# A change to a kernel

A Trainium2 kernel in raw Bass. Each change is traced through the code before it is run; then its result is given, and at the end why.

## The inputs

From the reference program:

~~~python
kernel_name = 'mk_macaron_d1_jaxref_r8_d97eaf'
_drawn_inputs = setup_inputs
def setup_inputs(seed: int=0):
    np.random.seed(seed)
    _w = jnp.asarray
    def _L0_attn_setup():
        import jax, jax.numpy as jnp
        import numpy as np
        HIDDEN = 128
        TILE = 128
        key = jax.random.key(seed)
        ks = jax.random.split(key, 9)
        B, S, D = (2, 512, HIDDEN)
        s = 1.0 / np.sqrt(D)
        return {'batch': jax.random.normal(ks[0], (B, S, D), jnp.float32), 'Wq': jax.random.normal(ks[1], (D, D), jnp.float32) * s, 'bq': jax.random.normal(ks[2], (D,), jnp.float32) * 0.01, 'Wk': jax.random.normal(ks[3], (D, D), jnp.float32) * s, 'bk': jax.random.normal(ks[4], (D,), jnp.float32) * 0.01, 'Wv': jax.random.normal(ks[5], (D, D), jnp.float32) * s, 'bv': jax.random.normal(ks[6], (D,), jnp.float32) * 0.01, 'Wo': jax.random.normal(ks[7], (D, D), jnp.float32) * s, 'bo': jax.random.normal(ks[8], (D,), jnp.float32) * 0.01}
    _L0_attn_in = _L0_attn_setup()
    def _L0_ffn_setup():
        import jax, jax.numpy as jnp
        import numpy as np
        TOP_K = 2
        E = 8
        D = 128
        F = 256
        B, S = (2, 128)
        key = jax.random.key(seed)
        ks = jax.random.split(key, 8)
        sc = 0.02
        return {'x_bsD': jax.random.normal(ks[0], (B, S, D), dtype=jnp.float32), 'router_DE': jax.random.normal(ks[1], (D, E), dtype=jnp.float32) * sc, 'w_in_shared_FD': jax.random.normal(ks[2], (F, D), dtype=jnp.float32) * sc, 'w_out_shared_DF': jax.random.normal(ks[3], (D, F), dtype=jnp.float32) * sc, 'w_swiglu_FD': jax.random.normal(ks[4], (F, D), dtype=jnp.float32) * sc, 'w_in_eDF': jax.random.normal(ks[5], (E, D, F), dtype=jnp.float32) * sc, 'w_swiglu_eDF': jax.random.normal(ks[6], (E, D, F), dtype=jnp.float32) * sc, 'w_out_eFD': jax.random.normal(ks[7], (E, F, D), dtype=jnp.float32) * sc}
    _L0_ffn_in = _L0_ffn_setup()
    _d = {'L0_attn_batch': _L0_attn_in['batch'], 'L0_attn_Wq': _L0_attn_in['Wq'], 'L0_attn_bq': _L0_attn_in['bq'], 'L0_attn_Wk': _L0_attn_in['Wk'], 'L0_attn_bk': _L0_attn_in['bk'], 'L0_attn_Wv': _L0_attn_in['Wv'], 'L0_attn_bv': _L0_attn_in['bv'], 'L0_attn_Wo': _L0_attn_in['Wo'], 'L0_attn_bo': _L0_attn_in['bo'], 'L0_ffn_router_DE': _L0_ffn_in['router_DE'], 'L0_ffn_w_in_shared_FD': _L0_ffn_in['w_in_shared_FD'], 'L0_ffn_w_out_shared_DF': _L0_ffn_in['w_out_shared_DF'], 'L0_ffn_w_swiglu_FD': _L0_ffn_in['w_swiglu_FD'], 'L0_ffn_w_in_eDF': _L0_ffn_in['w_in_eDF'], 'L0_ffn_w_swiglu_eDF': _L0_ffn_in['w_swiglu_eDF'], 'L0_ffn_w_out_eFD': _L0_ffn_in['w_out_eFD']}
    _x0 = _d['L0_attn_batch']
    _d['L0_attn_batch'] = jax.random.normal(jax.random.fold_in(jax.random.key(seed), 1), (16, 512, 128), dtype=_x0.dtype)
    del _x0
    return _d
def setup_inputs(seed=0):
    import zlib
    import numpy as np
    out = dict(_drawn_inputs(seed))
    spreads = {}
    factors = {'L0_attn_bq': 8.0,
     'L0_attn_bk': 8.0,
     'L0_attn_bv': 5.242,
     'L0_attn_bo': 5.433,
     'L0_ffn_router_DE': 8.0,
     'L0_ffn_w_in_shared_FD': 6.836,
     'L0_ffn_w_out_shared_DF': 6.76,
     'L0_ffn_w_swiglu_FD': 6.826,
     'L0_ffn_w_in_eDF': 8.0,
     'L0_ffn_w_swiglu_eDF': 8.0,
     'L0_ffn_w_out_eFD': 8.0}
    for name, (base, spread) in spreads.items():
        noise = np.random.default_rng([zlib.crc32(name.encode()), seed]).standard_normal(out[name].shape)
        drawn = base * np.exp(spread * noise) if base else spread * noise
        out[name] = jnp.asarray(drawn.astype(out[name].dtype))
    for name, factor in factors.items():
        out[name] = (out[name] * factor).astype(out[name].dtype)
    return out
~~~

## The kernel

This version passes the check below. Parts that the changes do not touch are left out, as marked.

~~~python
from contextlib import ExitStack
import concourse.bass as bass
from concourse import mybir
F32 = mybir.dt.float32
F32R = mybir.dt.float32r
BF16 = mybir.dt.bfloat16
I32 = mybir.dt.int32
U32 = mybir.dt.uint32
ACT = mybir.ActivationFunctionType
ALU = mybir.AluOpType
AXX = mybir.AxisListType.X
P = 128
BT = 4
TOPK = 2
# ... lines 15 to 32 left out
        self.before = self.base + self.n
# ... lines 34 to 37 left out
class At:
    def __init__(self, i, buf, uses, total):
        self.i, self.buf, self.uses = i, buf, uses
        self.live = not isinstance(i, int) or 0 <= i < total
# ... lines 42 to 57 left out
def due(count):
    return not isinstance(count, int) or count > 0
def macaron(nc, batch, wq, bq, wk, bk, wv, bv, wo, bo, router, w_in_sh, w_out_sh, w_sw_sh,
            w_in_e, w_sw_e, w_out_e, out):
    B, S, D = batch.shape
# ... lines 63 to 65 left out
    NB = T // BT
# ... lines 67 to 69 left out
    assert D == P and S == W and FC == 2 and E == 8
    CAP = N + P
    SLOTS = 8
    NT = -(-(TOPK * T + E - 1) // SLOTS) * SLOTS
    DUMMY = 8
    assert NT - TOPK * T <= DUMMY
    ROW = D + 1
    PADS = TOPK * N
    SCALE = float(D) ** -0.5
# ... lines 79 to 81 left out
    results = nc.dram_tensor("results", [PADS + (E + DUMMY) * P, D], F32).ap()
    results_t = results[0:PADS, :].rearrange("(k t p) d -> p k t d", k=TOPK, p=P)
    with ExitStack() as ctx:
# ... lines 85 to 91 left out
        X = sb("X", [P, T, D])
# ... lines 93 to 97 left out
        WOE = sb("WOE", [P, E * FC * D])
        SHH = sb("SHH", [P, 2 * F], F32R)
        SHL = sb("SHL", [P, 2 * F], F32R)
        WOS = sb("WOS", [P, FC, D])
        WT4 = sb("WT4", [P, 4, D])
# ... lines 103 to 105 left out
        bias_row = sb("bias_row", [1, 2, D])
        one_row = sb("one_row", [1, P])
        ident = sb("ident", [P, P])
        before = sb("before", [P, P], BF16)
# ... lines 110 to 112 left out
        dest = sb("dest", [P, TOPK, T], I32)
# ... lines 114 to 127 left out
        XN = sb("XN", [P, 2, BT, D])
# ... lines 129 to 136 left out
        TNH = sb("TNH", [P, 2, BT, TOPK])
        GATE = sb("GATE", [P, 2, BT, TOPK])
        HOT = sb("HOT", [P, BT, TOPK, E])
        HOTB = sb("HOTB", [P, BT, E], BF16)
        RANK = sb("RANK", [P, BT, E])
        PICK = sb("PICK", [P, BT, TOPK, E])
        POS = sb("POS", [P, 2, BT, TOPK], U32)
        PAY = sb("PAY", [P, 2, TOPK, BT, ROW])
# ... lines 145 to 155 left out
        YO = view(SLOTS * ROW, SLOTS, D)
        SSG = view(0, FC, W)
        SHH_T = view(FC * W, 2, FC * W)
        AN = view(0, BT, D)
# ... lines 160 to 170 left out
        Y2 = sb("Y2", [P, 2, TOPK, BT, D])
        big = sb("big", [P, 2, BT, W])
        V = sb("V", [P, 2, G, D])
# ... lines 174 to 179 left out
        vec = sem("vector_steps")
        act_s = sem("scalar_steps")
        pool_s = sem("pool_steps")
        k = dict((n, sem(n)) for n in (
            "weights_loaded small_loaded prep_transposed prep_read consts table_done pads_written "
            "normed xt_turned xt_copied xt_split scored topped tanh_done picked ranked "
            "rank_read gate_done pay0 pay1 placed up0 up1 silu0 silu1 hid0 hid1 down shared_added "
# ... lines 187 to 192 left out
        scattered = sems("scattered", 2)
# ... lines 194 to 198 left out
        def pool_carry(pool, which, n):
            if due(n):
# ... lines 201 to 213 left out
        wst = view(0, 6, D)
# ... lines 215 to 219 left out
        with nc.Block() as block:
# ... lines 221 to 234 left out
            def _(act):
# ... lines 236 to 240 left out
                for n, w in enumerate((wq, wk, wv, wo)):
                    act.dma_start(XN[:, 0, n, :], w).then_inc(small, 16)
# ... lines 243 to 250 left out
            def _(pool):
# ... lines 252 to 263 left out
                pool.tensor_copy(pad_rows[:, :, D:D + 1].bitcast(I32), ints[:, 0:E].unsqueeze(2)).then_inc(k["consts"], 1)
                st.did(pool.iota(dest[:, :, :], pattern=[[N, TOPK], [P, T]], base=0, channel_multiplier=1))
# ... lines 266 to 280 left out
                st.did(pool.tensor_copy(pad_rows[:, :, D:D + 1].bitcast(I32), ints[:, 0:E].unsqueeze(2)))
                st.settle()
            @block.tensor
            def _(pe):
# ... lines 285 to 288 left out
                for n in range(4):
                    pe.transpose(chunk(bank[1], n), XN[:, 0, n, :], ident[:, :])
# ... lines 291 to 306 left out
        def dve_table(dve, st, ffn):
# ... lines 308 to 318 left out
            st.did(dve.tensor_tensor(tee[:, :, :], upto[:, :, :], tiles.unsqueeze(1).to_broadcast([1, E, E]), ALU.mult))
# ... lines 320 to 323 left out
            st.did(dve.tensor_tensor(tbl, tile_no[:, :].unsqueeze(2).to_broadcast([1, NT, E]),
                                     ends.unsqueeze(1).to_broadcast([1, NT, E]), ALU.is_ge))
# ... lines 326 to 329 left out
            st.did(dve.tensor_tensor(tbl, tbl, tiles.unsqueeze(1).to_broadcast([1, NT, E]), ALU.mult))
            st.settle()
            st.did(dve.tensor_reduce(gone, tbl, AXX, ALU.add))
            st.did(dve.tensor_scalar(expert_of[:, :], ex, float(E - 1), None, ALU.min))
            st.settle()
            st.did(dve.tensor_tensor(row, tile_no[:, :], gone, ALU.subtract))
            st.did(dve.tensor_scalar(ex, ex, float(CAP), None, ALU.mult))
            st.settle()
            st.did(dve.scalar_tensor_tensor(out=row_of[:, :], in0=row, scalar=float(P), in1=ex,
                                            op0=ALU.mult, op1=ALU.add))
            st.signals(dve.tensor_copy(next_row[:, :], region[:, :]), k["table_done"], ffn + 1)
            st.settle()
        def xt_bank(done):
            return bank[3 if done else 0]
        def score_bank(done):
            return bank[1 if done else 7]
        def pe_route(pe, b, done):
            n = done + b.i
            pe.wait_ge(k["normed"], n + 1)
            for j in range(BT):
                mm = pe.transpose(chunk(xt_bank(done), j), XN[:, b.buf, j, :], ident[:, :])
            mm.then_inc(k["xt_turned"], 1)
        def pe_score(pe, b, done):
            n = done + b.i
            pe.wait_ge(k["xt_copied"], n + 1)
            if done and due(n):
                pe.wait_ge(k["rank_read"], n)
            for j in range(BT):
                mm = pe.matmul(score_bank(done)[:, j * E:(j + 1) * E], XT32[:, b.buf, j * P:(j + 1) * P], RT[:, :],
                               start=True, stop=True)
            mm.then_inc(k["scored"], 1)
        def pe_rank(pe, b, done):
            pe.wait_ge(k["picked"], done + b.i + 1)
            rk = bank[1][:, 0:BT * E]
            hot = HOTB[:, :, :].rearrange("p j e -> p (j e)")
            pe.matmul(rk, before[:, :], hot, start=True, stop=False)
            for s in range(1, BT):
                pe.matmul(rk[:, s * E:], ones[:, :], hot[:, 0:(BT - s) * E], start=False, stop=(s == BT - 1))
            tot = bank[1][:, BT * E:(BT + 1) * E]
            for j in range(BT):
                mm = pe.matmul(tot, ones[:, :], hot[:, j * E:(j + 1) * E], start=(j == 0), stop=(j == BT - 1))
            mm.then_inc(k["ranked"], 1)
        def act_copy_xt(act, b, done):
            n = done + b.i
            act.wait_ge(k["xt_turned"], n + 1)
            if done:
                act.wait_ge(k["xt_split"], n - 1)
            act.activation(XT32[:, b.buf, :], xt_bank(done)[:, :], ACT.Copy).then_inc(k["xt_copied"], 1)
        def act_gates(act, b, done):
            n = done + b.i
            act.wait_ge(k["topped"], n + 1)
            act.activation(TNH[:, b.buf, :, :], TOP[:, b.buf, :, 0:TOPK], ACT.Tanh, scale=0.5)\
               .then_inc(k["tanh_done"], 1)
        def act_payload(act, b, done):
            n = done + b.i
            act.wait_ge(k["gate_done"], n + 1)
            if due(BT * TOPK * 16 * (done // 2 + b.uses)):
                act.wait_ge(scattered[b.buf], BT * TOPK * 16 * (done // 2 + b.uses))
            for j in range(BT):
                ins = act.activation(PAY[:, b.buf, 1, j, 0:D], XN[:, b.buf, j, :], ACT.Copy,
                                     scale=GATE[:, b.buf, j, 1:2])
            ins.then_inc(k["pay1"], 1)
        def dve_moments(dve, st, b, which, sem_, count):
            dve.wait_ge(sem_, count)
            carry(dve, 1 + which)
            for j in range(BT):
                st.did(dve.bn_stats(ST[:, which, j, :], tile_of(X, BT * b.i + j).rearrange("p a d -> p (a d)")))
            return st.mark()
        def dve_mean_var(dve, st, b, which, after, name, done):
            dve.wait_ge(*after)
            carry(dve, 3 + which)
            for j in range(BT):
                ins = dve.bn_aggr(MV[:, which, j, :], ST[:, which, j, :])
            st.signals(ins, k[name], done + b.i + 1)
        def act_std(act, b, which, stats, name, done):
            act.wait_ge(k[stats], done + b.i + 1)
            act.activation(SD[:, which, :], MV[:, which, :, 1], ACT.Sqrt, bias=eps_c[:, :]).then_inc(k[name], 1)
        def dve_rstd(dve, st, b, which, name, done):
            dve.wait_ge(k[name], done + b.i + 1)
            st.did(dve.reciprocal(RST[:, which, :], SD[:, which, :]))
            return st.mark()
        def dve_norm(dve, st, b, done):
            n = done + b.i
            for j in range(BT):
                t = BT * b.i + j
                ins = dve.tensor_scalar(XN[:, b.buf, j:j + 1, :], tile_of(X, t), MV[:, 1, j, 0:1],
                                        RST[:, 1, j:j + 1], ALU.subtract, ALU.mult)
            st.signals(ins, k["normed"], n + 1)
        def act_high(act, b):
            act.activation(XTH[:, b.buf, :], xt_bank(0)[:, :], ACT.Copy).then_inc(k["xt_high"], 1)
        def dve_low(dve, st, b):
            dve.wait_ge(k["xt_high"], b.i + 1)
            st.signals(dve.tensor_tensor(XTL[:, b.buf, :], XT32[:, b.buf, :], XTH[:, b.buf, :].bitcast(F32),
                                         ALU.subtract), k["xt_split"], b.i + 1)
        def act_high_kept(act, b):
            act.activation(XTH[:, b.buf, :], cut(XTR, W * b.i, W), ACT.Copy).then_inc(k["xt_high"], 1)
        def dve_low_kept(dve, st, b):
            dve.wait_ge(k["xt_high"], NB + b.i + 1)
            st.signals(dve.tensor_tensor(XTL[:, b.buf, :], cut(XTR, W * b.i, W), XTH[:, b.buf, :].bitcast(F32),
                                         ALU.subtract), k["kept_split"], b.i + 1)
        def dve_top(dve, st, b, done):
            n = done + b.i
            dve.wait_ge(k["scored"], n + 1)
            st.did(dve.tensor_copy(SC[:, :, :].rearrange("p j e -> p (j e)"), score_bank(done)[:, 0:BT * E]))
            st.settle()
            carry(dve)
            for j in range(BT):
                ins = dve.max(TOP[:, b.buf, j, :], SC[:, j, :])
            st.signals(ins, k["topped"], n + 1)
            st.settle()
            carry(dve)
            for j in range(BT):
                st.did(dve.max_index(TOPI[:, j, :], TOP[:, b.buf, j, :], SC[:, j, :]))
            st.settle()
            st.did(dve.tensor_tensor(HOT[:, :, :, :],
                                     TOPI[:, :, 0:TOPK].unsqueeze(3).to_broadcast([P, BT, TOPK, E]),
                                     expert_no[:, :].unsqueeze(1).unsqueeze(1).to_broadcast([P, BT, TOPK, E]),
                                     ALU.is_equal))
            st.settle()
            st.signals(dve.tensor_tensor(HOTB[:, :, :], HOT[:, :, 0, :], HOT[:, :, 1, :], ALU.add), k["picked"], n + 1)
        def dve_payload(dve, st, b, done):
            n = done + b.i
            dve.wait_ge(k["tanh_done"], n + 1)
            if due(BT * TOPK * 16 * (done // 2 + b.uses)):
                dve.wait_ge(scattered[b.buf], BT * TOPK * 16 * (done // 2 + b.uses))
            st.signals(dve.tensor_scalar(GATE[:, b.buf, :, :], TNH[:, b.buf, :, :], 0.5, 0.5, ALU.mult, ALU.add), k["gate_done"], n + 1)
            where = dest[:, :, BT * b.i:BT * b.i + BT] if isinstance(b.i, int) else dest[:, :, ds(BT * b.i, BT)]
            st.did(dve.tensor_copy(PAY[:, b.buf, :, :, D:D + 1].bitcast(I32), where.unsqueeze(3)))
            st.settle()
            for j in range(BT):
                ins = dve.tensor_scalar(PAY[:, b.buf, 0, j, 0:D], XN[:, b.buf, j, :],
                                               GATE[:, b.buf, j, 0:1], None, ALU.mult)
            st.signals(ins, k["pay0"], n + 1)
        def dve_place(dve, st, b, done):
            dve.wait_ge(k["ranked"], done + b.i + 1)
            st.did(dve.tensor_tensor(RANK[:, :, :], bank[1][:, 0:BT * E].rearrange("p (j e) -> p j e", e=E),
                                     next_row[:, :].unsqueeze(1).to_broadcast([P, BT, E]), ALU.add))
            st.settle()
            st.signals(dve.tensor_tensor(next_row[:, :], bank[1][:, BT * E:(BT + 1) * E], next_row[:, :], ALU.add), k["rank_read"], done + b.i + 1)
            st.did(dve.tensor_tensor(PICK[:, :, :, :], HOT[:, :, :, :],
                                     RANK[:, :, :].unsqueeze(2).to_broadcast([P, BT, TOPK, E]), ALU.mult))
            st.settle()
            with nc.allow_low_precision(reason="row numbers: whole, below 2^24"):
                st.signals(dve.tensor_reduce(POS[:, b.buf, :, :], PICK[:, :, :, :], AXX, ALU.add), k["placed"], done + b.i + 1)
        def pool_scatter(pool, b, done):
            n = done + b.i
            pool.wait_ge(k["pay0"], n + 1)
            pool.wait_ge(k["pay1"], n + 1)
            pool.wait_ge(k["placed"], n + 1)
            pool_carry(pool, "carried_s", n)
            for j in range(BT):
                for c in range(TOPK):
                    pool.indirect_dma_start(pairs, bass.IndirectOffsetOnAxis(ap=POS[:, b.buf, j, c:c + 1], axis=0),
                                            PAY[:, b.buf, c, j, :], None).then_inc(scattered[b.buf], 16)
        def pe_shared_up(pe, b, done):
            n = done + b.i
            pe.wait_ge(k["xt_split" if done == 0 else "kept_split"], b.i + 1)
            hi, lo = XTH[:, b.buf, :], XTL[:, b.buf, :]
            for c in range(FC):
                if due(n):
                    pe.wait_ge(k[f"hid{c}"], n)
                for g in range(2):
                    ps = bank[2 + 2 * c + g]
                    w = slice(g * F + c * P, g * F + (c + 1) * P)
                    pe.matmul(ps[:, :], SHL[:, w], hi, start=True, stop=False)
                    pe.matmul(ps[:, :], SHH[:, w], lo, start=False, stop=False)
# ... lines 496 to 502 left out
        def dve_shared_mul(dve, st, b, done):
            n = done + b.i
            for c in range(FC):
                dve.wait_ge(k[f"silu{c}"], n + 1)
                st.signals(dve.tensor_tensor(SHH_T[:, b.buf, c * W:(c + 1) * W], bank[3 + 2 * c][:, :], SSG[:, c, :], ALU.mult), k[f"hid{c}"], n + 1)
        def pe_shared_down(pe, b, done):
            n = done + b.i
            pe.wait_ge(k["hid1"], n + 1)
            if (done or isinstance(n, int)) and due(n):
# ... lines 512 to 517 left out
        def dve_shared_add(dve, st, b, done):
            dve.wait_ge(k["down"], done + b.i + 1)
            st.signals(dve.scalar_tensor_tensor(out=x_block(b), in0=bank[6][:, :].rearrange("p (j d) -> p j d", d=D),
                                            scalar=0.5, in1=x_block(b), op0=ALU.mult, op1=ALU.add), k["shared_added"], done + b.i + 1)
        with nc.Block() as block:
# ... lines 523 to 530 left out
            def _(dve):
                st = Steps(dve, vec, vec_at[0])
                def body(at):
# ... lines 534 to 544 left out
                    if ahead.live:
                        seen = dve_moments(dve, st, ahead, 1, x_loaded[ahead.buf], 16 * (ahead.uses + 1))
# ... lines 547 to 564 left out
            def _(act):
                def body(at):
# ... lines 567 to 573 left out
                    if b.live:
                        act_payload(act, b, 0)
# ... lines 576 to 595 left out
            def _(pool):
                rolled(pool, NB, 0, 0, lambda at: pool_scatter(pool, at(0), 0))
                for s in scattered:
                    pool.wait_ge(s, BT * TOPK * 16 * NB // 2)
        def experts(done):
            first = done == 0
            ffn = 0 if first else 1
            with nc.Block() as block:
                @block.vector
                def _(dve):
                    st = Steps(dve, vec, vec_at[0])
                    def body(at):
                        nx, t, od = at(2), at(0), at(-2)
                        if t.live:
                            dve.wait_ge(k["e_silu"], done + t.i + 1)
                            st.signals(dve.tensor_tensor(H[:, t.buf % 2, :], bank[2 + t.buf % 2][:, F:2 * F],
                                                     SG[:, t.buf % 2, :], ALU.mult), k["e_hid"], done + t.i + 1)
                        if od.live:
                            dve.wait_ge(k["e_down"], done + od.i + 1)
                            if due(16 * (done // SLOTS + od.uses)):
                                dve.wait_ge(y_sent[od.buf], 16 * (done // SLOTS + od.uses))
                            st.signals(dve.tensor_scalar(YO[:, od.buf, :], bank[6 + od.buf % 2][:, 0:D], 0.5, None,
                                                     ALU.mult), k["e_out"], done + od.i + 1)
# ... lines 619 to 625 left out
                def _(pool):
                    def send(at):
# ... lines 628 to 630 left out
                        pool.indirect_dma_start(
                            results, bass.IndirectOffsetOnAxis(ap=XS[:, t.buf, D:D + 1].bitcast(U32), axis=0),
# ... lines 633 to 637 left out
                def _(sp):
# ... lines 639 to 646 left out
                    def load(r):
                        sp.reg_load(rows, row_of[0:1, ds(r * SLOTS, SLOTS)])
                        for u in range(SLOTS):
                            row = sp.snap(rows[u], min_val=0, max_val=E * CAP + (DUMMY - 1) * P)
                            if due((r + done // SLOTS) * 16):
# ... lines 652 to 674 left out
                def _(pe):
# ... lines 676 to 679 left out
                    def body(nx, t, ld, od, up_reg, down_reg, wanted=None):
# ... lines 681 to 693 left out
                        if od.live:
# ... lines 695 to 697 left out
                            for c in range(FC):
                                mm = pe.matmul(bank[6 + od.buf % 2][:, 0:D], HT[:, od.buf % 2, c * P:(c + 1) * P],
                                               WOE[:, ds(e * FC * D + c * D, D)], start=(c == 0), stop=(c == FC - 1))
# ... lines 701 to 707 left out
                        if nx.live:
                            pe.wait_ge(xs_loaded[nx.buf], 16 * (done // SLOTS + nx.uses + 1))
                            pe.transpose(bank[nx.buf % 2][:, 0:P], XS[:, nx.buf, 0:D], ident[:, :])\
# ... lines 711 to 734 left out
        def load_y(sp, b, done):
            if due(done + b.i - 1):
                sp.wait_ge(k["combined"], done + b.i - 1)
            src = results_t[:, :, BT * b.i:BT * b.i + BT, :] if isinstance(b.i, int) else results_t[:, :, ds(BT * b.i, BT), :]
            for c in range(TOPK):
                sp.dma_start(Y2[:, b.buf, c, :, :], src[:, c, :, :]).then_inc(y_loaded[b.buf], 8 * 2)
        def pool_sum(pool, b, done):
            pool.wait_ge(y_loaded[b.buf], 32 * (done // 2 + b.uses + 1))
# ... lines 743 to 751 left out
        with nc.Block() as block:
# ... lines 753 to 756 left out
            def _(dve):
# ... lines 758 to 763 left out
                def normalise(new):
                    for j in range(BT):
                        ins = dve.tensor_scalar(AN[:, j:j + 1, :], tile_of(X, BT * new.i + j),
                                                MV[:, 0, j, 0:1], RST[:, 0, j:j + 1],
                                                ALU.subtract, ALU.mult)
                    st.signals(ins, k["a_normed"], new.i + 1)
                def update(c):
                    dve.wait_ge(k["proj_made"], c.i + 1)
                    st.signals(dve.tensor_tensor(x_block(c), bank[3][:, :].rearrange("p (j d) -> p j d", d=D),
                                                 x_block(c), ALU.add), k["updated"], c.i + 1)
                    return st.mark()
                def weight(b, n, after):
# ... lines 776 to 779 left out
                    elif n == 1:
                        ins = dve.tensor_tensor(R2[:, :, :], R1[:, :, :], sm, ALU.mult)
# ... lines 782 to 787 left out
                    else:
                        ins = dve.tensor_tensor(R2[:, :, :], R1[:, :, :], R4[:, :, :].to_broadcast([P, BT, G]),
                                                ALU.mult)
                    st.did(ins)
                    return st.mark()
                def scale(b, a):
                    e3 = big[:, b.buf, a, :].rearrange("p (g c) -> p g c", c=P)
                    st.signals(dve.tensor_tensor(e3, e3, R2[:, a, :].unsqueeze(2).to_broadcast([P, G, P]),
                                                 ALU.mult), k["scaled"], BT * b.i + (a + 1))
# ... lines 797 to 822 left out
                        dve_payload(dve, st, out, NB)
                        dve_place(dve, st, out, NB)
                    if ahead.live:
                        added = dve_add_results(dve, st, ahead, 0)
                    if b.live:
                        r1 = weight(b, 0, (k["probs_ready"], BT * (b.i + 1)))
                    if upd.live:
                        seen_u = dve_moments(dve, st, upd, 1, *updated)
                    if b.live:
                        r2 = weight(b, 1, r1)
                    if ahead.live:
                        seen = dve_moments(dve, st, ahead, 0, *added)
                    if b.live:
                        r3 = weight(b, 2, r2)
                    if upd.live:
                        dve_mean_var(dve, st, upd, 1, seen_u, "r_stats", NB)
                    if b.live:
                        r3 = weight(b, 3, r3)
                    if ahead.live:
                        dve_mean_var(dve, st, ahead, 0, seen, "a_stats", 0)
                    if b.live:
                        r4 = weight(b, 4, r3)
                        weight(b, 5, r4)
                    if old.live:
                        dve_top(dve, st, old, NB)
                rolled(dve, NB, 2, 4, body, st, 2 * 25)
                dve_table(dve, st, 1)
                vec_at[0] = st.base + st.n
            @block.scalar
            def _(act):
                def exps(b, a):
                    act.wait_ge(k["m_ready"], BT * b.i + (a + 1))
                    for g in range(G):
                        ins = act.activation(big[:, b.buf, a, g * P:(g + 1) * P], chunk(bank[4 + a % 2], g),
                                             ACT.Exp, bias=NM[:, b.buf, a, g:g + 1],
                                             accum_out=SUM[:, b.buf, a, g:g + 1])
                    ins.then_inc(k["probs_ready"], 1)
                def copy_turned(c, g):
                    h = g // 2
                    if g % 2 == 0:
                        act.wait_ge(k["t_even"], 2 * c.i + (h + 1))
                        act.activation(PT[:, 0, :], bank[6][:, :], ACT.Copy).then_inc(k["c_even"], 1)
                    else:
                        act.wait_ge(k["t_odd"], 2 * c.i + (h + 1))
                        act.activation(PT[:, 1, :], bank[7][:, :], ACT.Copy).then_inc(k["c_odd"], 1)
                def body(at):
                    new, b, c, old, out = at(1), at(0), at(-1), at(-3), at(-4)
                    if new.live:
                        act_std(act, new, 0, "a_stats", "a_std", 0)
                    if old.live:
                        act_std(act, old, 1, "r_stats", "r_std", NB)
                    if out.live:
                        act_gates(act, out, NB)
                    if b.live:
                        exps(b, 0)
                        exps(b, 1)
                        act.wait_ge(k["v_made"], b.i + 1)
                        act.activation(V[:, b.buf, :, :].rearrange("p g d -> p (g d)"), bank[0][:, :], ACT.Copy)\
                           .then_inc(k["v_ready"], 1)
                        exps(b, 2)
                    if c.live:
                        copy_turned(c, 0)
                        copy_turned(c, 1)
                    if b.live:
                        exps(b, 3)
                    if c.live:
                        copy_turned(c, 2)
                    if new.live:
                        act.wait_ge(k["a_turned"], new.i + 1)
                        act.activation(AXT, bank[0][:, :], ACT.Copy).then_inc(k["a_copied"], 1)
                    if c.live:
                        copy_turned(c, 3)
                    if new.live:
                        act.wait_ge(k["q_made"], new.i + 1)
                        act.activation(QT, bank[4][:, :], ACT.Identity, bias=bq_s[:, :], scale=SCALE)\
                           .then_inc(k["q_ready"], 1)
                        act.wait_ge(k["k_made"], new.i + 1)
                        act.activation(KT, bank[5][:, :], ACT.Identity, bias=bk_s[:, :]).then_inc(k["k_ready"], 1)
                    if old.live:
                        act_copy_xt(act, old, NB)
# ... lines 903 to 910 stand in the diff
                def score(b, a):
                    if a == 0:
                        pe.wait_ge(k["k_ready"], b.i + 1)
                    if a >= 2:
                        pe.wait_ge(k["probs_ready"], BT * b.i + (a - 1))
                    pe.matmul(bank[4 + a % 2][:, :], QT[:, a * P:(a + 1) * P], KT,
                              start=True, stop=True).then_inc(k["s_made"], 1)
                def turn(c, g):
                    name = ("even", "odd")[g % 2]
                    if g == 0:
                        pe.wait_ge(k["scaled"], BT * (c.i + 1))
                    for a in range(BT):
                        mm = pe.transpose(chunk(bank[6 + g % 2], a), big[:, c.buf, a, g * P:(g + 1) * P],
                                          ident[:, :])
                    mm.then_inc(k["t_" + name], 1)
                def times_values(c, g):
                    name = ("even", "odd")[g % 2]
                    pe.wait_ge(k["c_" + name], 2 * c.i + (g // 2 + 1))
                    pe.matmul(bank[2][:, :], V[:, c.buf, g, :], PT[:, g % 2, :], start=(g == 0),
                              stop=(g == G - 1)).then_inc(k["av_made"], 1)
                def body(at):
                    new, b, c, old, out = at(1), at(0), at(-1), at(-3), at(-4)
                    if b.live:
                        score(b, 2)
                    if c.live:
                        turn(c, 0)
                        turn(c, 1)
                    if b.live:
                        score(b, 3)
                    if new.live:
                        pe.wait_ge(k["a_normed"], new.i + 1)
                        if due(new.i):
                            pe.wait_ge(k["v_ready"], new.i)
                        for j in range(BT):
                            mm = pe.transpose(chunk(bank[0], j), AN[:, j, :], ident[:, :])
                        mm.then_inc(k["a_turned"], 1)
                    if out.live:
                        pe_rank(pe, out, NB)
                    if c.live:
                        times_values(c, 0)
                        turn(c, 2)
                        times_values(c, 1)
                        turn(c, 3)
                    if old.live:
                        pe_route(pe, old, NB)
                    if new.live:
                        pe.wait_ge(k["a_copied"], new.i + 1)
                        if due(BT * new.i - 1):
                            pe.wait_ge(k["probs_ready"], BT * new.i - 1)
                        pe.matmul(bank[4][:, :], WT4[:, 0, :], AXT, start=True, stop=True)\
                          .then_inc(k["q_made"], 1)
                        if due(BT * new.i):
                            pe.wait_ge(k["probs_ready"], BT * new.i)
                        pe.matmul(bank[5][:, :], WT4[:, 1, :], AXT, start=True, stop=True)\
                          .then_inc(k["k_made"], 1)
                    if c.live:
                        times_values(c, 2)
                    if c.live:
                        times_values(c, 3)
                    if old.live:
                        pe_score(pe, old, NB)
                    if new.live:
                        score(new, 0)
                        score(new, 1)
                        for j in range(BT):
                            pe.matmul(chunk(bank[0], j), AXT[:, j * P:(j + 1) * P], WT4[:, 2, :],
                                      start=True, stop=False)
                            mm = pe.matmul(chunk(bank[0], j), one_row[:, :], bias_row[:, 0, :], start=False, stop=True)
                        mm.then_inc(k["v_made"], 1)
                    if c.live:
                        pe.wait_ge(k["ot_ready"], c.i + 1)
                        for j in range(BT):
                            pe.matmul(chunk(bank[3], j), OT[:, j * P:(j + 1) * P], WT4[:, 3, :], start=True, stop=False)
                            mm = pe.matmul(chunk(bank[3], j), one_row[:, :], bias_row[:, 1, :], start=False, stop=True)
                        mm.then_inc(k["proj_made"], 1)
                rolled(pe, NB, 1, 4, body)
            @block.gpsimd
            def _(pool):
                def body(at):
                    ahead, old, out = at(2), at(-3), at(-4)
# ... lines 991 to 996 stand in the diff
                        pool.tensor_copy(cut(XTR, W * old.i, W), XT32[:, old.buf, :]).then_inc(k["xt_split"], 1)
                rolled(pool, NB, 2, 4, body)
                for s in scattered:
                    pool.wait_ge(s, BT * TOPK * 16 * NB)
        experts(NT)
        with nc.Block() as block:
            @block.sync
            def _(sp):
                def body(at):
                    b, old = at(0), at(-2)
                    if b.live:
                        load_y(sp, b, NB)
                    if old.live:
                        sp.wait_ge(k["combined"], NB + old.i + 1)
                        if due(16 * old.uses):
                            sp.wait_ge(stored[old.buf], 16 * old.uses)
                        sp.dma_start(out_t[:, BT * old.i:BT * old.i + BT, :] if isinstance(old.i, int)
                                     else out_t[:, ds(BT * old.i, BT), :], x_block(old)).then_inc(stored[old.buf], 16)
                rolled(sp, NB, 0, 2, body)
                for s in stored:
                    sp.wait_ge(s, 16 * NB // 2)
            @block.gpsimd
            def _(pool):
                rolled(pool, NB, 0, 0, lambda at: pool_sum(pool, at(0), NB))
            @block.tensor
            def _(pe):
                def body(at):
                    new, b = at(1), at(0)
                    if new.live:
                        pe_shared_up(pe, new, NB)
                    if b.live:
                        pe_shared_down(pe, b, NB)
                rolled(pe, NB, 1, 0, body)
            @block.scalar
            def _(act):
                def body(at):
                    nxt, new = at(2), at(1)
                    if nxt.live:
                        act_high_kept(act, nxt)
                    if new.live:
                        act_shared(act, new, NB)
                rolled(act, NB, 2, 0, body)
            @block.vector
            def _(dve):
                st = Steps(dve, vec, vec_at[0])
                def body(at):
                    nxt, new, b = at(2), at(1), at(0)
                    if new.live:
                        dve_shared_mul(dve, st, new, NB)
                    if nxt.live:
                        dve_low_kept(dve, st, nxt)
                    if b.live:
                        dve_shared_add(dve, st, b, NB)
                        dve.wait_ge(k["shared_added"], NB + b.i + 1)
                        dve_add_results(dve, st, b, NB)
                rolled(dve, NB, 2, 0, body, st, 0)
_INS = ["L0_attn_batch", "L0_attn_Wq", "L0_attn_bq", "L0_attn_Wk", "L0_attn_bk", "L0_attn_Wv", "L0_attn_bv",
        "L0_attn_Wo", "L0_attn_bo", "L0_ffn_router_DE", "L0_ffn_w_in_shared_FD", "L0_ffn_w_out_shared_DF",
        "L0_ffn_w_swiglu_FD", "L0_ffn_w_in_eDF", "L0_ffn_w_swiglu_eDF", "L0_ffn_w_out_eFD"]
def kernel(**inputs):
    import numpy as np
    import concourse.bacc as bacc
    from concourse.bass_utils import run_bass_kernel_spmd as run
    nc = bacc.Bacc("TRN2", target_bir_lowering=False, num_devices=1)
    arrays, args = {}, []
    for name in _INS:
        a = np.ascontiguousarray(inputs[name])
        arrays[name] = a
        args.append(nc.dram_tensor(name, a.shape, mybir.dt.from_np(a.dtype), kind="ExternalInput").ap())
    shape = arrays["L0_attn_batch"].shape
    args.append(nc.dram_tensor("out", shape, F32, kind="ExternalOutput").ap())
    macaron(nc, *args)
    r = run(nc, [arrays], core_ids=[0])
    return r.results[0]["out"]
~~~

## The check

Each version is built for the chip and then run in the instruction-level simulator with its race detector on. The run must end, and the outputs must be finite and agree with the reference within bounds. A version can fail by a data race, a semaphore race, a deadlock, NaN or inf, wrong values, a read of memory that it has not written, or a refusal by the build. The simulator fills memory that was never written with NaN and refuses most reads of bytes that still belong to an earlier tile.

## Change 1, to the kernel above

~~~diff
--- before.py
+++ after.py
@@ -903,8 +903,6 @@
                     if c.live:
                         act.wait_ge(k["av_made"], 4 * (c.i + 1))
                         act.activation(OT, bank[2][:, :], ACT.Copy).then_inc(k["ot_ready"], 1)
-                    if out.live:
-                        act_payload(act, out, NB)
                 rolled(act, NB, 1, 4, body)
             @block.tensor
             def _(pe):
@@ -991,6 +989,12 @@
                     if ahead.live:
                         pool_sum(pool, ahead, 0)
                     if out.live:
+                        pool.wait_ge(k["gate_done"], NB + out.i + 1)
+                        if due(BT * TOPK * 16 * (NB // 2 + out.uses)):
+                            pool.wait_ge(scattered[out.buf], BT * TOPK * 16 * (NB // 2 + out.uses))
+                        pool.tensor_tensor(PAY[:, out.buf, 1, :, 0:D], XN[:, out.buf, :, :],
+                                           GATE[:, out.buf, :, 1:2].to_broadcast([P, BT, D]), ALU.mult)\
+                            .then_inc(k["pay1"], 1)
                         pool_scatter(pool, out, NB)
                     if old.live:
                         pool.wait_ge(k["xt_copied"], NB + old.i + 1)
~~~

### Trace

1. The diff, in order.
 - Scalar body, attention block: the call `act_payload(act, out, NB)` goes, after the `OT` copy. It touched `PAY[..,1,..]`, `XN`, `GATE`, `gate_done`, `scattered` and `pay1`.
 - GpSimd body: for `out`, a wait on `gate_done`, a conditional wait on `scattered[out.buf]`, and one `tensor_tensor` from `XN` and `GATE` column 1 into `PAY[:, out.buf, 1, :, 0:D]`, with `pay1` +1. It stands before `pool_scatter`.

2. Shapes and legality. `XN[:, buf, :, :]` is [128, 4, 128]. `GATE[:, buf, :, 1:2]` is [128, 4, 1], broadcast to [128, 4, 128]. The output is [128, 4, 128] with row step 129. All are fp32 in SBUF, so the rule against GpSimd touching PSUM is not met. The product is the same as the four scaled copies. No operand fault.

3. Counts. The removed call gave one `pay1` per block, and so does the new instruction. Block 0 of this phase brings it to NB+1, which is what `pool.wait_ge(k["pay1"], n + 1)` asks. Block 1 gives NB+2, and the last gives 2·NB. The wait is behind the instruction on the same queue, and completion raises the semaphore, so the scatter's payload has landed. This closes.

4. Does overwriting `PAY` race with earlier scatters? Each block adds 8·16 = 128 to `scattered[buf]`. Block 0 waits for 128·NB/2, all earlier scatters from that buffer. Block 2 waits for 128·(NB/2+1), which includes block 0. No later scatter on that buffer is in flight then. Closed by the copied wait.

5. Can the new waits deadlock? `gate_done` comes from `dve_payload` before `pay0`, which GpSimd already waited for. The scatters waited on were issued earlier. The `xt_split` copy is delayed only behind those same conditions. No new cycle appears.

6. Is `GATE` overwritten under the new read? Block i+2 writes the same half after `dve.wait_ge(scattered[b.buf], ...)`, which covers block i's scatters. Those were issued after `pay1` of i. Closed.

7. Is `XN` overwritten under the new read? It has two halves, and `dve_norm` writes `XN[:, b.buf, ...]` with no wait of its own. In trip m, `out` is m-4 and `old` is m-3. In trip m+1, `old` is m-2, whose half is that of m-4. With m=4, GpSimd reads half 0 for block 0 and trip 5 normalises block 2 into half 0.

8. What ordered this before? Scalar ended trip m with `act_payload` of m-4, then began trip m+1 with `act_std(act, old, 1, "r_stats", "r_std", NB)` for m-2. The Trainium skill's PSUM page calls the ScalarE queue strict FIFO. The reciprocal on Vector waits for `r_std`, and `dve_norm` needs that reciprocal. So `r_std` also protected `XN`. The removal breaks that chain, since `r_std` says nothing about GpSimd's new multiply.

9. Does another chain replace it?
 - `xt_split`: the copy for block i brings it to NB+i+1. `act_copy_xt` in trip m waits for NB+m-4, the copy of block m-5, made in GpSimd trip m-2. Too early.
 - `scattered`: `dve_payload` for block m-3 in trip m+1 waits for the scatters of m-5, in the other half. It says nothing about m-4.
 - `pool_sum`: in trip m it runs before the new multiply. The one of trip m+1 comes after it, and `dve_add_results` of trip m+1 would wait for that. But that call stands after `dve_payload`, and no `dve_norm` appears from there to the end of the body, so the normalisation lies in the left-out earlier part.
 - `normed` to `xt_turned` orders only the tensor engine's read of `XN`.

10. First trips and last: block 0 against block 2 is the first exposed pair, the same pattern repeats in middle trips, and block NB-3 against NB-1 is the last. Blocks NB-2 and NB-1 have no later writer in this phase. The left-out vector lines could hold a direct wait on `pay1`; no printed line does, and the old order needed none.

11. Weighing: shapes, counts, `PAY` and `GATE` close. The unordered pair is the GpSimd read of `XN` against the Vector write two blocks later. A slow trip between them may keep values right, but nothing printed orders them, so the race detector is expected to report it before any value is compared.

Verdict before the run: it fails with a data race (chance of passing: 24 in 100).

### Result

The version failed with a data race.

~~~text
RaceCondition: Single-core race (core 0)
WRITE(XN) without proper synchronization with prior op READ(XN) which is Pool instruction #453, but this WRITE is only synchronized with Pool instructions through #452.
Prior Instruction I-5832 :  PL TensorTensor wait:S[scattered0]>=1024 out=[dt.float32@PAY_set+516:[[2064, 128], [129, 4], [1, 128]]] in=[dt.float32@XN_set:[[1024, 128], [1, 512]], dt.float32@GATE_set+1:[[16, 128], [2, 4], [0, 128]]] op=AluOpType.mult  update:S[pay1]++1
Current Instruction I-3466 : DVE TensorScalarPtr wait:S[vector_steps]>=341 out=[dt.float32@XN_set:[[1024, 128], [1, 128]]] in=[dt.float32@X_set+1024:[[8192, 128], [1, 128]], dt.float32@MV_set+8:[[16, 128], [1, 1]], dt.float32@RST_set+4:[[8, 128], [1, 1]]] op0=AluOpType.subtract reverse0=False op1=AluOpType.mult reverse1=False apply_transpose=False is_tensor_scalar_addr=False is_scalar_tensor_tensor=False is_tensor_tensor_scan=False negate_second_output=False 
~~~

## Trying a fix

Steps 7 and 8 found it: Pool #453, `scattered0` >= 1024, is block 0's multiply reading `XN` half 0; the Vector write from `X_set+1024` is block 2's `dve_norm`, ordered only through #452. The repair must order that write after block n-2's multiply; here it waits for that block's `pay1`.

~~~diff
--- before.py
+++ after.py
@@ -411,4 +411,6 @@
         def dve_norm(dve, st, b, done):
             n = done + b.i
+            if done:
+                dve.wait_ge(k["pay1"], n - 1)
             for j in range(BT):
                 t = BT * b.i + j
~~~

Block n-2 raises `pay1` to n-1, so the wait covers exactly the last GpSimd read of that half. That multiply is one trip earlier and needs `gate_done` from the earlier Vector trip, so no cycle shows. The next `pay1` needs a `gate_done` that likely follows the normalisation, so the count should not race. The risk is the left-out order of the Vector body and of `pool_sum`. `GATE` and `PAY` keep their `scattered` waits. Chance of passing: 88 in 100.

The patched version passed the check.

The run confirms that `dve.wait_ge(k["pay1"], n - 1)` orders the pair and hides no second fault from the check; the patched version was not run on a chip. It cures the fault and keeps the multiply on GpSimd, but Vector can no longer normalise ahead of it. "covers exactly the last GpSimd read" holds from block 2; for blocks 0 and 1 the counts come from Scalar. A `pay1` wait on Scalar before the `act_std` that raises `r_std` would be another place; it was not run.

## Why change 1 failed

A write must be ordered after another engine's earlier read of the same bytes; the rule comes from the message. Before the change, `act_payload` ended a Scalar trip and the next trip's `act_std` for `old` followed it on that in-order queue, so `r_std` protected `XN`. The Trainium skill's architecture page calls unsynchronised concurrent access a real hazard, so a chip could send corrupted payload rows; damage on a chip is not run.

The trace in hindsight. Steps 7 and 8 decided it: the two-block reuse of `XN`, and the `r_std` chain from Scalar that vanished with the move. Both hold, and so do the counts of steps 3 and 4. One detail of step 8 is false: where `new` is live, as in trip 5, the Scalar trip begins with `act_std(act, new, 0, "a_stats", "a_std", 0)`, and the call that raises `r_std` comes second. Both calls follow `act_payload` on the queue, so the chain stands.

Step 9 placed the normalisation in left-out vector lines by elimination, and its remark on `dve_add_results` also rests on unprinted lines. Step 10 left open a hidden direct wait on `pay1`. The failing run settles that no chain in the left-out lines ordered the read before the write, and the patched version shows that a wait on `pay1` does.

To carry over. When a read moves from one engine to another, find the next writer of that buffer and check whether its protection came from the old engine's in-order queue through some unrelated semaphore, here `r_std`.
